# Separating semaphore waits from the LayerNorm statistics instructions on the Vector engine

A Trainium2 kernel in raw Bass, reviewed for correctness before it was run.

## The reference

~~~python
import numpy as np
import jax
import jax.numpy as jnp
def _softmax(x, axis=-1):
    return jax.nn.softmax(x, axis=axis)
def _gelu(x):
    return jax.nn.gelu(x, approximate=True)
def _silu(x):
    return jax.nn.silu(x)
def _sigmoid(x):
    return jax.nn.sigmoid(x)
def _layernorm(x, axis=-1, eps=1e-05):
    m = jnp.mean(x, axis=axis, keepdims=True)
    v = jnp.var(x, axis=axis, keepdims=True)
    return (x - m) / jnp.sqrt(v + eps)
def _scatter_add(tgt, idx, src, axis=0):
    return tgt.at[idx].add(src)
def _segment_sum(src, seg, n):
    return jax.ops.segment_sum(src, seg, n)
kernel_name = 'mk_decoder_preln_d1_seqx_r8_770497'
def setup_inputs(seed: int=0):
    np.random.seed(seed)
    _w = jnp.asarray
    def _rec_inputs():
        import jax
        import jax.numpy as jnp
        _rk = jax.random.key(seed)
        x = 7.22e-05 + 1 * jax.random.normal(jax.random.fold_in(_rk, 1), (32, 128, 128), jnp.float32)
        _lenS = 128 - jax.random.randint(jax.random.fold_in(_rk, 7), (32,), 0, max(1, 128 // 4) + 1, jnp.int32)
        _lenS2 = 128 - jax.random.randint(jax.random.fold_in(_rk, 8), (32,), 0, max(1, 128 // 4) + 1, jnp.int32)
        _ctx_1024P = jax.random.normal(jax.random.fold_in(_rk, 11), (32, 16, 128), jnp.float32)
        _ctx_1024c = jax.random.dirichlet(jax.random.fold_in(_rk, 511), 0.3 * jnp.ones((16,), jnp.float32), (32, 128))
        _ctx_1024t = jnp.einsum('bsk,bkd->bsd', _ctx_1024c, _ctx_1024P)
        _ctx_1024t = _ctx_1024t * jax.lax.rsqrt(jnp.mean(jnp.square(_ctx_1024t)) + 1e-12) * 0.953939
        ctx_1024 = 4.13588e-05 + 0.999923 * (_ctx_1024t + 0.3 * jax.random.normal(jax.random.fold_in(_rk, 611), (32, 128, 128), jnp.float32))
        _validS = jnp.arange(128)[None, :] < _lenS[:, None]
        _validS2 = jnp.arange(128)[None, :] < _lenS2[:, None]
        _causal = jnp.tril(jnp.ones((128, 128), dtype=bool))
        mask_BxSxS2_ik1 = jnp.where(jnp.broadcast_to(_validS2[:, None, :], (32, 128, 128)), 1, 0).astype(jnp.int32)
        return (x, ctx_1024, mask_BxSxS2_ik1)
    x, ctx_1024, mask_BxSxS2_ik1 = _rec_inputs()
    def _L0_attn_setup():
        import jax, jax.numpy as jnp
        import numpy as np
        B, L, D = (4, 512, 128)
        PHAZOR_SCALE_START = 32.0
        PHAZOR_SCALE_END = 2048.0
        key = jax.random.key(seed)
        ks = jax.random.split(key, 7)
        x = jax.random.normal(ks[0], (B, L, D), dtype=jnp.float32)
        phazor_init_re = jax.random.normal(ks[1], (D,), dtype=jnp.float32)
        phazor_init_im = jax.random.normal(ks[2], (D,), dtype=jnp.float32)
        phazor_angle = jax.random.normal(ks[3], (D,), dtype=jnp.float32)
        ln_minus_ln_phazor_abs = jax.random.normal(ks[4], (D,), dtype=jnp.float32)
        last_conv_re = jax.random.normal(ks[5], (D,), dtype=jnp.float32)
        last_conv_im = jax.random.normal(ks[6], (D,), dtype=jnp.float32)
        ln_phazor_scale = jnp.exp(jnp.linspace(np.log(1.0 / PHAZOR_SCALE_START), np.log(1.0 / PHAZOR_SCALE_END), D)).astype(jnp.float32)
        return {'x': x, 'phazor_init_re': phazor_init_re, 'phazor_init_im': phazor_init_im, 'phazor_angle': phazor_angle, 'ln_minus_ln_phazor_abs': ln_minus_ln_phazor_abs, 'last_conv_re': last_conv_re, 'last_conv_im': last_conv_im, 'ln_phazor_scale': ln_phazor_scale}
    _L0_attn_all = _L0_attn_setup()
    _L0_attn_in = {k: v for k, v in _L0_attn_all.items() if k in ('phazor_init_re', 'phazor_init_im', 'phazor_angle', 'ln_minus_ln_phazor_abs', 'last_conv_re', 'last_conv_im', 'ln_phazor_scale')}
    del _L0_attn_all
    def _L0_xattn_setup():
        import jax, jax.numpy as jnp
        import numpy as np
        H = 16
        D_MODEL = 128
        DK = D_MODEL // H
        NEG = -1000000000.0
        def _split_heads(x, B, S):
            return x.reshape(B, S, H, DK).transpose(0, 2, 1, 3)
        key = jax.random.key(seed)
        ks = jax.random.split(key, 13)
        B, S, D = (4, 256, D_MODEL)
        scale = 1.0 / np.sqrt(D)
        inp = {'q': jax.random.normal(ks[0], (B, S, D), jnp.float32), 'k': jax.random.normal(ks[1], (B, S, D), jnp.float32), 'v': jax.random.normal(ks[2], (B, S, D), jnp.float32), 'mask': jax.random.randint(ks[3], (B, S, S), 0, 2, jnp.int32), 'Wq': jax.random.normal(ks[4], (D, D), jnp.float32) * scale, 'bq': jnp.zeros((D,), jnp.float32), 'Wk': jax.random.normal(ks[5], (D, D), jnp.float32) * scale, 'bk': jnp.zeros((D,), jnp.float32), 'Wv': jax.random.normal(ks[6], (D, D), jnp.float32) * scale, 'bv': jnp.zeros((D,), jnp.float32), 'Wo': jax.random.normal(ks[7], (D, D), jnp.float32) * scale, 'bo': jnp.zeros((D,), jnp.float32)}
        return inp
    _L0_xattn_all = _L0_xattn_setup()
    _L0_xattn_in = {k: v for k, v in _L0_xattn_all.items() if k in ('Wq', 'bq', 'Wk', 'bk', 'Wv', 'bv', 'Wo', 'bo')}
    del _L0_xattn_all
    def _L0_ffn_setup():
        import jax, jax.numpy as jnp
        import numpy as np
        BLOCK = 16
        _GRID = jnp.array([0.0, 0.5, 1.0, 1.5, 2.0, 3.0, 4.0, 6.0], dtype=jnp.float32)
        _MID = jnp.array([0.25, 0.75, 1.25, 1.75, 2.5, 3.5, 5.0], dtype=jnp.float32)
        def fp4_quant_dequant(x):
            shape = x.shape
            xb = x.reshape(shape[:-1] + (shape[-1] // BLOCK, BLOCK))
            scale = jnp.max(jnp.abs(xb), axis=-1, keepdims=True) / 6.0
            scale = jnp.maximum(scale, jnp.float32(1e-12))
            xn = xb / scale
            idx = jnp.searchsorted(_MID, jnp.abs(xn))
            q = _GRID[idx] * jnp.sign(xn) * scale
            return q.reshape(shape)
        def fp4_linear(x, w):
            xq = fp4_quant_dequant(x)
            wq = fp4_quant_dequant(w)
            return jnp.einsum('bsk,nk->bsn', xq, wq)
        key = jax.random.key(seed)
        k1, k2, k3, k4 = jax.random.split(key, 4)
        H, I = (128, 352)
        x = jax.random.normal(k1, (4, 512, H), dtype=jnp.float32)
        w_gate = jax.random.normal(k2, (I, H), dtype=jnp.float32) * 0.02
        w_up = jax.random.normal(k3, (I, H), dtype=jnp.float32) * 0.02
        w_down = jax.random.normal(k4, (H, I), dtype=jnp.float32) * 0.02
        return {'x': x, 'w_gate': w_gate, 'w_up': w_up, 'w_down': w_down}
    _L0_ffn_all = _L0_ffn_setup()
    _L0_ffn_in = {k: v for k, v in _L0_ffn_all.items() if k in ('w_gate', 'w_up', 'w_down')}
    del _L0_ffn_all
    return {'x': x, 'ctx_1024': ctx_1024, 'mask_BxSxS2_ik1': mask_BxSxS2_ik1, 'L0_attn_phazor_init_re': _L0_attn_in['phazor_init_re'], 'L0_attn_phazor_init_im': _L0_attn_in['phazor_init_im'], 'L0_attn_phazor_angle': _L0_attn_in['phazor_angle'], 'L0_attn_ln_minus_ln_phazor_abs': _L0_attn_in['ln_minus_ln_phazor_abs'], 'L0_attn_last_conv_re': _L0_attn_in['last_conv_re'], 'L0_attn_last_conv_im': _L0_attn_in['last_conv_im'], 'L0_attn_ln_phazor_scale': _L0_attn_in['ln_phazor_scale'], 'L0_xattn_Wq': _L0_xattn_in['Wq'], 'L0_xattn_bq': _L0_xattn_in['bq'], 'L0_xattn_Wk': _L0_xattn_in['Wk'], 'L0_xattn_bk': _L0_xattn_in['bk'], 'L0_xattn_Wv': _L0_xattn_in['Wv'], 'L0_xattn_bv': _L0_xattn_in['bv'], 'L0_xattn_Wo': _L0_xattn_in['Wo'], 'L0_xattn_bo': _L0_xattn_in['bo'], 'L0_ffn_w_gate': _L0_ffn_in['w_gate'], 'L0_ffn_w_up': _L0_ffn_in['w_up'], 'L0_ffn_w_down': _L0_ffn_in['w_down']}
def reference(x, ctx_1024, mask_BxSxS2_ik1, L0_attn_phazor_init_re, L0_attn_phazor_init_im, L0_attn_phazor_angle, L0_attn_ln_minus_ln_phazor_abs, L0_attn_last_conv_re, L0_attn_last_conv_im, L0_attn_ln_phazor_scale, L0_xattn_Wq, L0_xattn_bq, L0_xattn_Wk, L0_xattn_bk, L0_xattn_Wv, L0_xattn_bv, L0_xattn_Wo, L0_xattn_bo, L0_ffn_w_gate, L0_ffn_w_up, L0_ffn_w_down):
    import jax
    import jax.numpy as jnp
    def _L0_attn_ref(x, phazor_init_re, phazor_init_im, phazor_angle, ln_minus_ln_phazor_abs, last_conv_re, last_conv_im, ln_phazor_scale):
        import jax, jax.numpy as jnp
        import numpy as np
        B, L, D = (4, 512, 128)
        PHAZOR_SCALE_START = 32.0
        PHAZOR_SCALE_END = 2048.0
        b, length, d = x.shape
        dtype = x.dtype
        xc = x.astype(jnp.complex64)
        decay = jnp.exp(ln_minus_ln_phazor_abs)
        phazor = jnp.exp((phazor_angle * 1j - decay) * ln_phazor_scale)
        t = jnp.arange(length, dtype=jnp.float32)[:, None]
        phazor_progression = phazor[None, :] ** t
        phazor_init = phazor_init_re + 1j * phazor_init_im
        filt = phazor_progression * phazor_init[None, :]
        filter_fft = jnp.fft.fft(filt, n=2 * length, axis=0)
        x_fft = jnp.fft.fft(xc, n=2 * length, axis=1)
        conv_filter_x = jnp.fft.ifft(filter_fft[None] * x_fft, axis=1)[:, :length]
        last_conv = (last_conv_re + 1j * last_conv_im)[None, None, :]
        conv_with_past = conv_filter_x + last_conv * phazor_progression[None] * phazor[None, None, :]
        gate = 1.0 - jnp.exp(-decay * ln_phazor_scale)
        y = conv_with_past * gate
        return y.real.astype(dtype)
    def _L0_xattn_ref(q, k, v, mask, Wq, bq, Wk, bk, Wv, bv, Wo, bo):
        import jax, jax.numpy as jnp
        import numpy as np
        H = 16
        D_MODEL = 128
        DK = D_MODEL // H
        NEG = -1000000000.0
        def _split_heads(x, B, S):
            return x.reshape(B, S, H, DK).transpose(0, 2, 1, 3)
        B, S, D = q.shape
        qh = _split_heads(q @ Wq.T + bq, B, S)
        kh = _split_heads(k @ Wk.T + bk, B, S)
        vh = _split_heads(v @ Wv.T + bv, B, S)
        scores = jnp.einsum('bhqd,bhkd->bhqk', qh, kh) / np.sqrt(DK)
        scores = jnp.where(mask[:, None, :, :] == 0, NEG, scores)
        attn = jax.nn.softmax(scores, axis=-1)
        out = jnp.einsum('bhqk,bhkd->bhqd', attn, vh)
        out = out.transpose(0, 2, 1, 3).reshape(B, S, D)
        return out @ Wo.T + bo
    def _L0_ffn_ref(x, w_gate, w_up, w_down):
        import jax, jax.numpy as jnp
        import numpy as np
        BLOCK = 16
        _GRID = jnp.array([0.0, 0.5, 1.0, 1.5, 2.0, 3.0, 4.0, 6.0], dtype=jnp.float32)
        _MID = jnp.array([0.25, 0.75, 1.25, 1.75, 2.5, 3.5, 5.0], dtype=jnp.float32)
        def fp4_quant_dequant(x):
            shape = x.shape
            xb = x.reshape(shape[:-1] + (shape[-1] // BLOCK, BLOCK))
            scale = jnp.max(jnp.abs(xb), axis=-1, keepdims=True) / 6.0
            scale = jnp.maximum(scale, jnp.float32(1e-12))
            xn = xb / scale
            idx = jnp.searchsorted(_MID, jnp.abs(xn))
            q = _GRID[idx] * jnp.sign(xn) * scale
            return q.reshape(shape)
        def fp4_linear(x, w):
            xq = fp4_quant_dequant(x)
            wq = fp4_quant_dequant(w)
            return jnp.einsum('bsk,nk->bsn', xq, wq)
        gate = fp4_linear(x, w_gate)
        y = fp4_linear(x, w_up)
        h = jax.nn.silu(gate) * y
        return fp4_linear(h, w_down)
    x = x + _L0_attn_ref(_layernorm(x, axis=-1), L0_attn_phazor_init_re, L0_attn_phazor_init_im, L0_attn_phazor_angle, L0_attn_ln_minus_ln_phazor_abs, L0_attn_last_conv_re, L0_attn_last_conv_im, L0_attn_ln_phazor_scale)
    x = x + _L0_xattn_ref(_layernorm(x, axis=-1), ctx_1024, ctx_1024, mask_BxSxS2_ik1, L0_xattn_Wq, L0_xattn_bq, L0_xattn_Wk, L0_xattn_bk, L0_xattn_Wv, L0_xattn_bv, L0_xattn_Wo, L0_xattn_bo)
    x = x + _L0_ffn_ref(_layernorm(x, axis=-1), L0_ffn_w_gate, L0_ffn_w_up, L0_ffn_w_down)
    return x
_drawn_inputs = setup_inputs
def setup_inputs(seed=0):
    import zlib
    import numpy as np
    out = dict(_drawn_inputs(seed))
    spreads = {'L0_xattn_bq': (0.0, 0.34),
     'L0_xattn_bk': (0.0, 0.8),
     'L0_xattn_bv': (0.0, 0.1),
     'L0_xattn_bo': (0.0, 0.1)}
    factors = {'L0_attn_phazor_init_im': 4.034,
     'L0_attn_phazor_angle': 3.798,
     'L0_attn_last_conv_re': 8.0,
     'L0_attn_last_conv_im': 8.0,
     'L0_ffn_w_gate': 6.531,
     'L0_ffn_w_up': 6.393,
     'L0_ffn_w_down': 6.41}
    for name, (base, spread) in spreads.items():
        noise = np.random.default_rng([zlib.crc32(name.encode()), seed]).standard_normal(out[name].shape)
        drawn = base * np.exp(spread * noise) if base else spread * noise
        out[name] = jnp.asarray(drawn.astype(out[name].dtype))
    for name, factor in factors.items():
        out[name] = (out[name] * factor).astype(out[name].dtype)
    return out
~~~

## The kernel before

This version passed the check below.

Parts that the change does not touch are left out, as marked.

~~~python
from contextlib import ExitStack
import concourse.bass as bass
from concourse import mybir
F32 = mybir.dt.float32
BF16 = mybir.dt.bfloat16
I32 = mybir.dt.int32
U32 = mybir.dt.uint32
ALU = mybir.AluOpType
ACT = mybir.ActivationFunctionType
AX_X = mybir.AxisListType.X
P = 128
EPS = 1e-5
BLOCK = 16
TINY_SCALE = 1e-12
MASKED = -float(2 ** 60)
TIE_DOWN = 1.0 + 2.0 ** -22
TWO_PI = 6.283185307179586
TURN = 6.283185
ROUND = 1.5 * 2.0 ** 23
EXPONENT_BITS = 0x7F800000
GRID_MAGIC = 1.5 * 2.0 ** 22
Q_PARTS = (0, 0, 0, 1, 1, 2)
K_PARTS = (0, 1, 2, 0, 1, 0)
def positive(eng, sem, value):
    if isinstance(value, int) and value <= 0:
        return
    eng.wait_ge(sem, value)
def build_decoder(nc, x, ctx_in, mask_in, init_re, init_im, angle, ln_abs, last_re, last_im, ln_scale,
                  Wq, bq, Wk, bk, Wv, bv, Wo, bo, w_gate, w_up, w_down, out):
    B, S, D = x.shape
    H, DK = 16, 8
    G = 4
    NG = H // G
    F = w_gate.shape[0]
    FT = [(c, min(P, F - c)) for c in range(0, F, P)]
    NT = len(FT)
    NC = len(Q_PARTS)
    KROWS = NC * DK
    MROWS = 2
    TAPS = S + 2
    CH = 16
    NCH = D // CH
    WB = (2 * NT * P + F) // BLOCK
    SCALE = DK ** -0.5
    ANGLES = 11
    STAGES = 9
    WFQ_AFTER = 5
    carry_at = [0]
    parts_dram = nc.dram_tensor("qk_parts", [2, 2, 3, P, S], BF16).ap()
    taps_dram = nc.dram_tensor("padded_taps", [D, 2 * S], F32).ap()
    with ExitStack() as stack:
        def sb(name, shape, dt=F32):
            return stack.enter_context(nc.sbuf_tensor(name, shape, dt))
        def sem(name):
            return stack.enter_context(nc.semaphore(name))
        bank = [stack.enter_context(nc.psum_tensor(f"bank{i}", [P, 512], F32)) for i in range(8)]
        X = sb("X", [P, B, D])
        XN1 = sb("XN1", [P, B, D])
        T = sb("T", [P, D, S])
        par = sb("par", [P, 7])
        col = sb("col", [P, 12])
        steps_i = sb("steps_i", [P, TAPS], I32)
        steps = sb("steps", [P, TAPS])
        ang = sb("ang", [P, 2, TAPS])
        rnd = sb("rnd", [P, 2, TAPS])
        wave = sb("wave", [P, 2, TAPS])
        mag = sb("mag", [P, TAPS])
        pw = sb("pw", [P, 2, TAPS])
        tmp = sb("tmp", [P, S])
        taps = sb("taps", [P, 2 * S])
        carry = sb("carry", [P, S])
        carryT = sb("carryT", [P, D])
        stat = sb("stat", [P, B, 6])
        MV = sb("MV", [P, B, 2])
        ROW_STAT = [sb(f"ROW_STAT{i}", [P, 4, 6]) for i in range(2)]
        ROW_MV = [sb(f"ROW_MV{i}", [P, 4, 2]) for i in range(2)]
        eps_row = sb("eps_row", [P, 2])
        neg_half = sb("neg_half", [P, B])
        IF = sb("IF", [P, P])
        IP = sb("IP", [P, P])
        zeros = sb("zeros", [P, S])
        FLIP = sb("FLIP", [P, P])
        IB = sb("IB", [P, P], BF16)
        W4 = sb("W4", [P, 4, D])
        WT = sb("WT", [P, 4, D])
        bqk = sb("bqk", [P, 2])
        bqk_dh = sb("bqk_dh", [P, 2])
        BV = sb("BV", [P, D])
        BO = sb("BO", [P, D])
        WF = sb("WF", [P, WB * BLOCK])
        WFQ = sb("WFQ", [P, WB * BLOCK])
        WGU = sb("WGU", [P, 2, F])
        WD = sb("WD", [P, NT, D])
        XN2 = [sb(f"XN2_{i}", [P, D]) for i in range(2)]
        CTX = [sb(f"CTX{i}", [P, D]) for i in range(2)]
        XCT = [sb(f"XCT{i}", [P, 2, S]) for i in range(2)]
        QF = [sb(f"QF{i}", [P, 2, S]) for i in range(2)]
        REST = sb("REST", [P, 2, S])
        PARTS = [sb(f"PARTS{i}", [P, 2, 3, S], BF16) for i in range(2)]
        QS = [sb(f"QS{i}", [P, H, S], BF16) for i in range(4)]
        KS = [sb(f"KS{i}", [P, H, S], BF16) for i in range(4)]
        VZ = [sb(f"VZ{i}", [P, NG, G, 64]) for i in range(4)]
        MI = [sb(f"MI{i}", [P, S], I32) for i in range(2)]
        MB = [sb(f"MB{i}", [P, S], BF16) for i in range(4)]
        NM = [sb(f"NM{i}", [P, H]) for i in range(2)]
        MS = [sb(f"MS{i}", [P, MROWS, H], BF16) for i in range(2)]
        MT = [sb(f"MT{i}", [MROWS * H, S], BF16) for i in range(2)]
        PT = [sb(f"PT{i}", [P, G * S]) for i in range(NG)]
        YC = PT[0:2]
        OT = [sb(f"OT{i}", [P, 2 * S]) for i in range(2)]
        RZ = sb("RZ", [P, H])
        ON = [sb(f"ON{i}", [P, D]) for i in range(2)]
        ONT = [sb(f"ONT{i}", [P, S]) for i in range(2)]
        NB = F // BLOCK
        NX = D // BLOCK
        freed = T[:].rearrange("p d s -> p (d s)")
        taken = [0]
        def again(width):
            taken[0] += width
            return freed[:, taken[0] - width:taken[0]]
        XN3 = [again(D) for i in range(2)]
        XQ = [again(D) for i in range(2)]
        XQT = [again(S) for i in range(2)]
        SG = [again(F) for i in range(2)]
        UP = [again(F) for i in range(2)]
        HH = [again(F) for i in range(2)]
        HQ = [again(F) for i in range(2)]
        HQT = [again(NT * S).rearrange("p (j s) -> p j s", j=NT) for i in range(2)]
        OUT = [again(D) for i in range(2)]
        class Quantiser:
            def __init__(self, allocate, width, copies):
                blocks = width // BLOCK
                self.max = allocate(blocks)
                self.nudged = allocate(blocks)
                self.inv = allocate(blocks)
                self.norm = allocate(width)
                self.power = allocate(width)
                self.magic = allocate(width)
                self.sum = allocate(width)
                self.scale = [allocate(blocks) for i in range(copies)]
                self.grid = [allocate(width) for i in range(copies)]
        q_w_scratch = sb("q_w_scratch", [P, 4 * (NT * P // BLOCK) + 5 * NT * P])
        w_taken = [0]
        def apart(width):
            w_taken[0] += width
            return q_w_scratch[:, w_taken[0] - width:w_taken[0]]
        q_w = Quantiser(apart, NT * P, 1)
        q_x = Quantiser(again, D, 2)
        q_h = Quantiser(again, F, 2)
        x_in = sem("x_in")
        par_in = sem("par_in")
        w4_in = sem("w4_in")
        bias_in = sem("bias_in")
        wf_in = sem("wf_in")
        pool_ready = sem("pool_ready")
        act_step = sem("act_step")
        dve_step = sem("dve_step")
        taps_ready = sem("taps_ready")
        taps_out = sem("taps_out")
        toeplitz_in = [sem(f"toeplitz_in{i}") for i in range(NCH)]
        setup_mm = sem("setup_mm")
        weights_ready = sem("weights_ready")
        wf_zeroed = sem("wf_zeroed")
        wfq_ready = sem("wfq_ready")
        xn1_ready = sem("xn1_ready")
        yc_ready = sem("yc_ready")
        conv_turned = sem("conv_turned")
        conv_done = sem("conv_done")
        conv_added = sem("conv_added")
        ctx_loaded = [sem(f"ctx_loaded{i}") for i in range(2)]
        mask_loaded = [sem(f"mask_loaded{i}") for i in range(2)]
        xn2_ready = sem("xn2_ready")
        bo_added = sem("bo_added")
        mb_ready = sem("mb_ready")
        xT_done = sem("xT_done")
        xct_ready = sem("xct_ready")
        proj_done = sem("proj_done")
        qf_ready = sem("qf_ready")
        v_ready = sem("v_ready")
        p1_ready = sem("p1_ready")
        rest_ready = sem("rest_ready")
        p2_ready = sem("p2_ready")
        p3_ready = sem("p3_ready")
        parts_out = [sem(f"parts_out{i}") for i in range(2)]
        qk_in = [sem(f"qk_in{i}") for i in range(4)]
        s_done = sem("s_done")
        max_done = sem("max_done")
        m1_ready = sem("m1_ready")
        m2_ready = sem("m2_ready")
        mT_done = sem("mT_done")
        mt_ready = sem("mt_ready")
        m_in = [sem(f"m_in{i}") for i in range(4)]
        st_done = sem("st_done")
        exp_done = sem("exp_done")
        pv_done = sem("pv_done")
        ot_ready = sem("ot_ready")
        oT_done = sem("oT_done")
        rz_ready = sem("rz_ready")
        on_ready = sem("on_ready")
        onT_done = sem("onT_done")
        ont_ready = sem("ont_ready")
        wo_done = sem("wo_done")
        x2_ready = sem("x2_ready")
        var1_ready = sem("var1_ready")
        rstd1_ready = sem("rstd1_ready")
        stat2_ready = sem("stat2_ready")
        stat3_ready = sem("stat3_ready")
        mv2_ready = sem("mv2_ready")
        mv3_ready = sem("mv3_ready")
        var2_ready = sem("var2_ready")
        var3_ready = sem("var3_ready")
        rstd2_ready = sem("rstd2_ready")
        rstd3_ready = sem("rstd3_ready")
        xn3_ready = sem("xn3_ready")
        w_stage = sem("w_stage")
        x_stage = sem("x_stage")
        h_stage = sem("h_stage")
        xq_ready = sem("xq_ready")
        xqT_done = sem("xqT_done")
        xqt_ready = sem("xqt_ready")
        gu_done = sem("gu_done")
        sg_ready = sem("sg_ready")
        up_ready = sem("up_ready")
        hh_ready = sem("hh_ready")
        hq_ready = sem("hq_ready")
        hT_done = sem("hT_done")
        hqt_ready = sem("hqt_ready")
        down_done = sem("down_done")
        out_ready = sem("out_ready")
        out_stored = [sem(f"out_stored{i}") for i in range(2)]
        def batch(i, k):
            return 4 * i + k
        def tile_of(i, k):
            return X[:, bass.ds(batch(i, k), 1), :].rearrange("p o d -> p (o d)")
        xT_ps = bank[4][:, 0:2 * S]
        mT_ps = bank[4][0:MROWS * H, 256:256 + S // 2].bitcast(BF16)
        q_ps, k_ps, v_ps = (bank[5][:, j * S:(j + 1) * S] for j in range(3))
# ... lines 238 to 242 left out
        FIRST, LAST = -3, B
# ... lines 244 to 265 left out
        def _(sp):
# ... lines 267 to 309 left out
            def gather(i, k):
# ... lines 311 to 317 left out
                for side, (dst, parts) in enumerate(((QS[k % 4], Q_PARTS), (KS[k % 4], K_PARTS))):
                    row = 0
                    while row < NC:
                        run = 1
                        rise = parts[row + 1] - parts[row] if row + 1 < NC else 0
                        if rise in (0, 1):
                            while row + run < NC and parts[row + run] - parts[row + run - 1] == rise:
# ... lines 325 to 348 left out
        def _(pool):
# ... lines 350 to 379 left out
            for slot in range(4):
                pool.affine_select(out=KS[slot][:], in_=KS[slot][:], pattern=[[0, H], [0, S]],
                                   compare_op=ALU.not_equal, fill=1.0, base=-KROWS - 1,
                                   channel_multiplier=1).then_inc(pool_ready, 1)
            def deviation(i, k, before):
                if not there(i, k):
                    return
                n = batch(i, k)
                pool.wait_ge(var2_ready if before else var3_ready, n + 1)
                v = MV[:, bass.ds(n, 1), 1:2].rearrange("p o d -> p (o d)")
                pool.tensor_tensor(v, v, neg_half[:, 0:1], ALU.pow)\
                    .then_inc(rstd2_ready if before else rstd3_ready, 1)
            def prepare(i, k):
                if not there(i, k):
# ... lines 394 to 502 left out
                positive(act, pv_done, 2 * n - 2 + g // 2 + 1)
                act.activation(PT[g][:], bank[2 + g % 2][:], ACT.Exp, scale=SCALE).then_inc(exp_done, 1)
            def take_o(i, k):
                if not there(i, k):
                    return
                n = batch(i, k)
                act.wait_ge(pv_done, 2 * n + 2)
                positive(act, oT_done, n - 1)
                act.activation(OT[k % 2][:], pv_ps, ACT.Identity).then_inc(ot_ready, 1)
            def take_on(i, k):
                if not there(i, k):
                    return
                n = batch(i, k)
                act.wait_ge(onT_done, n + 1)
                positive(act, wo_done, n - 1)
                act.activation(ONT[k % 2][:], onT_ps, ACT.Identity).then_inc(ont_ready, 1)
            def max_rows(i, k):
                if not there(i, k):
                    return
                act.wait_ge(mt_ready, batch(i, k) + 1)
                act.dma_start(QS[k % 4][KROWS:KROWS + MROWS], MT[k % 2][:]).then_inc(m_in[k % 4], 16)
            def step(i, t):
                take_o(i, t - 1)
                take_xT(i, t + 3)
                exps(i, t, 0)
                take_qk(i, t + 3)
                exps(i, t, 1)
                take_on(i, t - 1)
                exps(i, t, 2)
                exps(i, t, 3)
                max_rows(i, t + 1)
            attention(act, step)
            def ffn_step(i, t):
                if there(i, t + 2):
                    n, slot = batch(i, t + 2), (t + 2) % 2
                    act.wait_ge(xqT_done, n + 1)
                    positive(act, gu_done, n - 1)
                    act.activation(XQT[slot], bank[4][:, 0:S], ACT.Identity).then_inc(xqt_ready, 1)
                if there(i, t):
                    n, slot = batch(i, t), t % 2
                    act.wait_ge(hT_done, n + 1)
                    positive(act, down_done, n - 1)
                    act.activation(HQT[slot][:, 0:NT - 1, :], bank[5][:, 0:(NT - 1) * S], ACT.Identity)\
                        .then_inc(hqt_ready, 1)
                    rows = FT[-1][1]
                    act.activation(HQT[slot][0:rows, NT - 1, :], bank[5][0:rows, (NT - 1) * S:NT * S],
                                   ACT.Identity).then_inc(hqt_ready, 1)
                if there(i, t + 2):
                    n, slot = batch(i, t + 2), (t + 2) % 2
                    act.wait_ge(gu_done, n + 1)
                    positive(act, hh_ready, n - 1)
                    act.activation(SG[slot], bank[2 * slot][:, 0:F], ACT.Silu).then_inc(sg_ready, 1)
                    act.activation(UP[slot], bank[2 * slot + 1][:, 0:F], ACT.Identity)\
                        .then_inc(up_ready, 1)
                if there(i, t):
                    n, slot = batch(i, t), t % 2
                    act.wait_ge(down_done, n + 1)
                    positive(act, out_stored[slot], 16 * (2 * i + t // 2))
                    act.activation(OUT[slot], bank[6 + slot][:, 0:D], ACT.Identity).then_inc(out_ready, 1)
            feed_forward(act, ffn_step)
        @block.vector
        def _(dve):
            count = [0]
            def link(ins):
                count[0] += 1
                ins.then_inc(dve_step, 1)
                dve.wait_ge(dve_step, count[0])
            def rounded(dst, src):
                link(dve.tensor_scalar(dst, src, ROUND, ROUND, ALU.add, ALU.subtract))
            dve.memset(WF[:], 0.0).then_inc(wf_zeroed, 1)
            dve.memset(taps[:, S:2 * S], 0.0).then_inc(dve_step, 1)
            dve.memset(eps_row[:, 0:1], 0.0).then_inc(dve_step, 1)
            dve.memset(eps_row[:, 1:2], EPS).then_inc(dve_step, 1)
            count[0] = 3
            dve.wait_ge(act_step, 1)
            dve.wait_ge(pool_ready, 10)
            link(dve.scalar_tensor_tensor(col[:, 1:2], col[:, 0:1], -1.0, par[:, 6:7], ALU.mult, ALU.mult))
            link(dve.scalar_tensor_tensor(col[:, 5:6], par[:, 2:3], 1.0 / TWO_PI, par[:, 6:7],
                                          ALU.mult, ALU.mult))
            rounded(col[:, 6:7], col[:, 5:6])
            link(dve.tensor_tensor(col[:, 3:4], col[:, 5:6], col[:, 6:7], ALU.subtract))
            link(dve.tensor_scalar(ang[:, 1, :], steps[:], col[:, 3:4], None, ALU.mult))
            link(dve.tensor_scalar(ang[:, 0, :], ang[:, 1, :], 0.25, None, ALU.add))
            rounded(rnd[:], ang[:])
            link(dve.tensor_tensor(ang[:], ang[:], rnd[:], ALU.subtract))
            assert count[0] == ANGLES
            dve.wait_ge(act_step, 4)
            link(dve.tensor_scalar(col[:, 4:5], col[:, 2:3], -1.0, 1.0, ALU.mult, ALU.add))
            link(dve.tensor_tensor(pw[:], wave[:], mag[:].unsqueeze(1).broadcast_to([P, 2, TAPS]), ALU.mult))
            link(dve.tensor_scalar(tmp[:], pw[:, 1, 1:S + 1], par[:, 1:2], col[:, 4:5], ALU.mult, ALU.mult))
            link(dve.tensor_scalar(taps[:, 0:S], pw[:, 0, 1:S + 1], par[:, 0:1], col[:, 4:5],
                                   ALU.mult, ALU.mult))
            dve.tensor_tensor(taps[:, 0:S], taps[:, 0:S], tmp[:], ALU.subtract).then_inc(taps_ready, 1)
            dve.wait_ge(taps_ready, 1)
            link(dve.tensor_scalar(tmp[:], pw[:, 1, 0:S], par[:, 5:6], col[:, 4:5], ALU.mult, ALU.mult))
            link(dve.tensor_scalar(carry[:], pw[:, 0, 0:S], par[:, 4:5], col[:, 4:5], ALU.mult, ALU.mult))
            link(dve.tensor_tensor(carry[:], carry[:], tmp[:], ALU.subtract))
            carry_at[0] = count[0]
            dve.wait_ge(x_in, 16 * 4)
            for b in range(B):
                ins = dve.bn_stats(stat[:, b, :], X[:, b, :])
            link(ins)
            for b in range(B):
                ins = dve.bn_aggr(MV[:, b, :], stat[:, b, :])
            link(ins)
            dve.tensor_scalar(MV[:, :, 1], MV[:, :, 1], EPS, None, ALU.add).then_inc(var1_ready, 1)
            dve.wait_ge(rstd1_ready, 1)
            for b in range(B):
                ins = dve.tensor_scalar(XN1[:, b, :], X[:, b, :], MV[:, b, 0:1], MV[:, b, 1:2],
                                        ALU.subtract, ALU.mult)
            ins.then_inc(xn1_ready, 1)
            def quantise(stage, q, slot, src, width):
                blocks = width // BLOCK
                def b3(a):
                    return a.rearrange("p (b e) -> p b e", e=BLOCK)
                if stage == 0:
                    return dve.tensor_reduce(q.max[:, 0:blocks], b3(src), AX_X, ALU.max,
                                             apply_absolute_value=True)
                if stage == 1:
                    return dve.tensor_scalar(q.nudged[:, 0:blocks], q.max[:, 0:blocks], TIE_DOWN / 6.0,
                                             TINY_SCALE, ALU.mult, ALU.max)
                if stage == 2:
                    return dve.tensor_scalar(q.scale[slot][:, 0:blocks], q.max[:, 0:blocks], 1.0 / 6.0,
                                             TINY_SCALE, ALU.mult, ALU.max)
                if stage == 3:
                    return dve.reciprocal(q.inv[:, 0:blocks], q.nudged[:, 0:blocks])
                if stage == 4:
                    return dve.tensor_tensor(b3(q.norm[:, 0:width]), b3(src),
                                             q.inv[:, 0:blocks].unsqueeze(2).broadcast_to([P, blocks, BLOCK]),
                                             ALU.mult)
                if stage == 5:
                    return dve.tensor_scalar(q.power[:, 0:width].bitcast(U32), q.norm[:, 0:width].bitcast(U32),
                                             EXPONENT_BITS, None, ALU.bitwise_and)
                if stage == 6:
                    return dve.tensor_scalar(q.magic[:, 0:width], q.power[:, 0:width], 1.0, GRID_MAGIC,
                                             ALU.max, ALU.mult)
                if stage == 7:
                    return dve.tensor_tensor(q.sum[:, 0:width], q.norm[:, 0:width], q.magic[:, 0:width],
                                             ALU.add)
                return dve.tensor_tensor(q.grid[slot][:, 0:width], q.sum[:, 0:width], q.magic[:, 0:width],
                                         ALU.subtract)
            dve.wait_ge(wf_in, 16 * (2 * NT + 1))
            for j, width in enumerate((NT * P, NT * P, F)):
                part = slice(j * NT * P, j * NT * P + width)
                blocks = width // BLOCK
                for stage in range(STAGES):
                    if stage > 0:
                        dve.wait_ge(w_stage, STAGES * j + stage)
                    quantise(stage, q_w, 0, WF[:, part], width).then_inc(w_stage, 1)
                dve.wait_ge(w_stage, STAGES * (j + 1))
                dve.tensor_tensor(WFQ[:, part].rearrange("p (b e) -> p b e", e=BLOCK),
                                  q_w.grid[0][:, 0:width].rearrange("p (b e) -> p b e", e=BLOCK),
                                  q_w.scale[0][:, 0:blocks].unsqueeze(2).broadcast_to([P, blocks, BLOCK]),
                                  ALU.mult).then_inc(wfq_ready, 1)
            for c in range(NCH):
                dve.wait_ge(conv_turned, c + 1)
                xc = X[:, :, c * CH:(c + 1) * CH]
                dve.tensor_tensor(xc, xc, bank[4 + c % 2][:].rearrange("p (d b) -> p b d", b=B), ALU.add)\
                    .then_inc(conv_added, 1)
            dve.wait_ge(conv_added, NCH)
            def moments(i, k, before):
                if not there(i, k):
                    return
                if not before:
                    dve.wait_ge(x2_ready, batch(i, k) + 1)
                dve.bn_stats(ROW_STAT[before][:, k % 4, :], tile_of(i, k))\
                    .then_inc(stat2_ready if before else stat3_ready, 1)
            def mean(i, k, before):
                if not there(i, k):
                    return
                dve.wait_ge(stat2_ready if before else stat3_ready, batch(i, k) + 1)
                dve.bn_aggr(ROW_MV[before][:, k % 4, :], ROW_STAT[before][:, k % 4, :])\
                    .then_inc(mv2_ready if before else mv3_ready, 1)
            def variance(i, k, before):
                if not there(i, k):
                    return
                n = batch(i, k)
                dve.wait_ge(mv2_ready if before else mv3_ready, n + 1)
                dve.tensor_tensor(MV[:, bass.ds(n, 1), :].rearrange("p o d -> p (o d)"),
                                  ROW_MV[before][:, k % 4, :], eps_row[:], ALU.add)\
                    .then_inc(var2_ready if before else var3_ready, 1)
            def norm2(i, k):
                if not there(i, k):
                    return
                n = batch(i, k)
                dve.wait_ge(rstd2_ready, n + 1)
                positive(dve, xT_done, n - 1)
                dve.tensor_scalar(XN2[k % 2][:], tile_of(i, k), MV[:, bass.ds(n, 1), 0:1].rearrange("p o d -> p (o d)"),
                                  MV[:, bass.ds(n, 1), 1:2].rearrange("p o d -> p (o d)"), ALU.subtract, ALU.mult).then_inc(xn2_ready, 1)
            def first_part(i, k):
                if not there(i, k):
                    return
                n = batch(i, k)
                dve.wait_ge(qf_ready, 2 * (n + 1))
                positive(dve, pv_done, 2 * (n - 3))
                vz = VZ[k % 4][:]
                dst = bass.AP(tensor=vz.tensor, offset=vz.offset,
                              ap=[list(vz.ap[0]), [G * 64, NG], [64 + DK, G], [1, DK]])
                dve.tensor_tensor(dst, v_ps.rearrange("p (g j d) -> p g j d", g=NG, j=G),
                                  BV[:].rearrange("p (g j d) -> p g j d", g=NG, j=G), ALU.add)\
                    .then_inc(v_ready, 1)
                positive(dve, parts_out[k % 2], 16 * (2 * i + k // 2))
                dve.tensor_copy(PARTS[k % 2][:, :, 0, :], QF[k % 2][:]).then_inc(p1_ready, 1)
            def mask_bias(i, k):
                if not there(i, k):
                    return
                n = batch(i, k)
                dve.wait_ge(mask_loaded[k % 2], 16 * (2 * i + k // 2 + 1))
                positive(dve, st_done, NG * (n - 3))
                dve.tensor_scalar(MB[k % 4][:], MI[k % 2][:], 0, MASKED, ALU.is_equal, ALU.mult)\
                    .then_inc(mb_ready, 1)
            def maxima(i, k, g):
                if not there(i, k):
                    return
                n = batch(i, k)
                dve.wait_ge(s_done, NG * n + g + 1)
                if g == 0:
                    positive(dve, m2_ready, n - 1)
                dve.tensor_reduce(NM[k % 2][:, G * g:G * (g + 1)],
                                  bank[g % 2][:].rearrange("p (h s) -> p h s", h=G), AX_X, ALU.max,
                                  negate=True).then_inc(max_done, 1)
            def max_parts(i, k):
                if not there(i, k):
                    return
                n = batch(i, k)
                dve.wait_ge(max_done, NG * (n + 1))
                positive(dve, mT_done, n - 1)
                dve.tensor_copy(MS[k % 2][:, 0, :], NM[k % 2][:]).then_inc(m1_ready, 1)
                dve.wait_ge(m1_ready, n + 1)
                dve.tensor_tensor(MS[k % 2][:, 1, :], NM[k % 2][:], MS[k % 2][:, 0, :],
                                  ALU.subtract).then_inc(m2_ready, 1)
            def take_mT(i, k):
                if not there(i, k):
                    return
                n = batch(i, k)
                dve.wait_ge(mT_done, n + 1)
                positive(dve, m_in[(k - 2) % 4], 16 * (i + (k - 2) // 4 + 1))
                dve.tensor_copy(MT[k % 2][:], mT_ps).then_inc(mt_ready, 1)
            def normalise(i, k):
                if not there(i, k):
                    return
                n = batch(i, k)
                dve.wait_ge(oT_done, n + 1)
                o4 = oT_ps.rearrange("p (g z h d) -> p g z h d", g=NG, z=2, h=G)
                dve.reciprocal(RZ[:].rearrange("p (g h) -> p g h", g=NG), o4[:, :, 1, :, 0])\
                    .then_inc(rz_ready, 1)
                dve.wait_ge(rz_ready, n + 1)
                positive(dve, onT_done, n - 1)
                dve.tensor_tensor(ON[k % 2][:].rearrange("p (g h d) -> p g h d", g=NG, h=G),
                                  o4[:, :, 0, :, :],
                                  RZ[:].rearrange("p (g h) -> p g h", g=NG).unsqueeze(3)
                                  .broadcast_to([P, NG, G, DK]), ALU.mult).then_inc(on_ready, 1)
            def residual(i, k):
                if not there(i, k):
                    return
                n = batch(i, k)
                dve.wait_ge(wo_done, n + 1)
                dve.wait_ge(bo_added, n + 1)
                dve.tensor_tensor(tile_of(i, k), wo_ps, tile_of(i, k), ALU.add).then_inc(x2_ready, 1)
            def step(i, t):
                maxima(i, t + 1, 0)
                moments(i, t + 5, True)
                mean(i, t - 2, False)
                maxima(i, t + 1, 1)
                mean(i, t + 5, True)
                normalise(i, t - 1)
                variance(i, t - 2, False)
                first_part(i, t + 3)
                maxima(i, t + 1, 2)
                variance(i, t + 5, True)
                mask_bias(i, t + 3)
                maxima(i, t + 1, 3)
                max_parts(i, t + 1)
                norm2(i, t + 4)
                take_mT(i, t + 1)
                residual(i, t - 1)
                moments(i, t - 1, False)
            for n in range(2):
                moments(0, n, True)
                mean(0, n, True)
                variance(0, n, True)
            norm2(0, 0)
            attention(dve, step)
            mean(0, B - 1, False)
            variance(0, B - 1, False)
            def ffn_step(i, t):
                x_too, h_too = there(i, t + 3), there(i, t + 1)
                nx, x_slot = batch(i, t + 3), (t + 3) % 2
                nh, h_slot = batch(i, t + 1), (t + 1) % 2
                if x_too:
                    dve.wait_ge(rstd3_ready, nx + 1)
                    dve.tensor_scalar(XN3[x_slot], tile_of(i, t + 3),
                                      MV[:, bass.ds(nx, 1), 0:1].rearrange("p o d -> p (o d)"),
                                      MV[:, bass.ds(nx, 1), 1:2].rearrange("p o d -> p (o d)"), ALU.subtract, ALU.mult).then_inc(xn3_ready, 1)
                    dve.wait_ge(xn3_ready, nx + 1)
                    positive(dve, xq_ready, nx - 1)
                if h_too:
                    dve.wait_ge(hh_ready, nh + 1)
                    positive(dve, hq_ready, nh - 1)
                for stage in range(STAGES):
                    if x_too:
                        if stage > 0:
                            dve.wait_ge(x_stage, STAGES * nx + stage)
                        quantise(stage, q_x, x_slot, XN3[x_slot], D).then_inc(x_stage, 1)
                    if h_too:
                        if stage > 0:
                            dve.wait_ge(h_stage, STAGES * nh + stage)
                        quantise(stage, q_h, h_slot, HH[h_slot], F).then_inc(h_stage, 1)
            feed_forward(dve, ffn_step)
        @block.tensor
        def _(pe):
            pe.wait_ge(pool_ready, 10)
            pe.wait_ge(w4_in, 16 * 4)
            for j in range(4):
                mm = pe.transpose(bank[4][:, j * D:(j + 1) * D], W4[:, j, :], IF[:])
            mm.then_inc(setup_mm, 1)
            pe.wait_ge(bias_in, 16 * 4)
            pe.matmul(bank[5][:, 0:2], IP[:], bqk[:],
                      start=True, stop=True).then_inc(setup_mm, 1)
            pe.wait_ge(dve_step, carry_at[0])
            pe.transpose(bank[6][:, 0:D], carry[:], IF[:]).then_inc(setup_mm, 1)
            pe.wait_ge(weights_ready, 5)
            pe.wait_ge(xn1_ready, 1)
            def turn_conv(c):
                acc = bank[4 + c % 2]
                if c >= 2:
                    pe.wait_ge(conv_added, c - 1)
                pe.matmul(acc[:], FLIP[:],
                          carryT[:, c * CH:(c + 1) * CH].unsqueeze(2).broadcast_to([P, CH, B]),
                          start=True, stop=False, skip_group_check=True)
                pe.wait_ge(yc_ready, c + 1)
# ... lines 834 to 919 left out
            def turn_max(i, k):
# ... lines 921 to 923 left out
                pe.wait_ge(m2_ready, n + 1)
                pe.wait_ge(xct_ready, min(n + 3, B) if isinstance(n, int) else n + 3)
                pe.transpose(mT_ps, MS[k % 2][:].rearrange("p c h -> p (c h)"), IB[:]).then_inc(mT_done, 1)
            def weigh_v(i, k, r):
# ... lines 928 to 941 left out
            def turn_o(i, k):
# ... lines 943 to 945 left out
                pe.wait_ge(ot_ready, n + 1)
                positive(pe, x2_ready, n)
                for r in range(2):
                    mm = pe.transpose(oT_ps[:, r * S:(r + 1) * S], OT[k % 2][:, r * S:(r + 1) * S], IF[:])
# ... lines 950 to 979 left out
            attention(pe, step)
            pe.wait_ge(x2_ready, B)
            def ffn_step(i, t):
                if there(i, t + 2):
# ... lines 984 to 1012 left out
_INS = ['x', 'ctx_1024', 'mask_BxSxS2_ik1', 'L0_attn_phazor_init_re', 'L0_attn_phazor_init_im',
# ... lines 1014 to 1017 left out
_OUTS = [((32, 128, 128), 'float32')]
def kernel(**inputs):
# ... lines 1020 to 1025 left out
    for name in _INS:
        a = _np.ascontiguousarray(inputs[name])
        arrays[f"in_{name}_dram"] = a
        args.append(nc.dram_tensor(f"in_{name}_dram", a.shape, _mybir.dt.from_np(a.dtype), kind="ExternalInput").ap())
    for i, (shape, dtype) in enumerate(_OUTS):
        dt = _mybir.dt.from_np(_np.dtype(dtype))
        args.append(nc.dram_tensor(f"out_{i}_dram", shape, dt, kind="ExternalOutput").ap())
# ... lines 1033 to 1037 left out
~~~

## The change

The change keeps the waits before `bn_stats` and `bn_aggr` off those instructions in the second and third LayerNorm. A helper `wait_apart` performs the same wait and then issues a one-column `memset` into a scratch tensor that nothing reads. The statistics instruction therefore follows a short Vector instruction instead of following the wait directly. Results and cross-engine synchronisation are meant to stay the same.

~~~diff
--- before.py
+++ after.py
@@ -73,8 +73,9 @@
         stat = sb("stat", [P, B, 6])
         MV = sb("MV", [P, B, 2])
         ROW_STAT = [sb(f"ROW_STAT{i}", [P, 4, 6]) for i in range(2)]
         ROW_MV = [sb(f"ROW_MV{i}", [P, 4, 2]) for i in range(2)]
+        unused = sb("unused", [P, 1])
         eps_row = sb("eps_row", [P, 2])
         neg_half = sb("neg_half", [P, B])
         IF = sb("IF", [P, P])
         IP = sb("IP", [P, P])
@@ -659,19 +660,22 @@
                 xc = X[:, :, c * CH:(c + 1) * CH]
                 dve.tensor_tensor(xc, xc, bank[4 + c % 2][:].rearrange("p (d b) -> p b d", b=B), ALU.add)\
                     .then_inc(conv_added, 1)
             dve.wait_ge(conv_added, NCH)
+            def wait_apart(sem, value):
+                dve.wait_ge(sem, value)
+                dve.memset(unused[:], 0.0)
             def moments(i, k, before):
                 if not there(i, k):
                     return
                 if not before:
-                    dve.wait_ge(x2_ready, batch(i, k) + 1)
+                    wait_apart(x2_ready, batch(i, k) + 1)
                 dve.bn_stats(ROW_STAT[before][:, k % 4, :], tile_of(i, k))\
                     .then_inc(stat2_ready if before else stat3_ready, 1)
             def mean(i, k, before):
                 if not there(i, k):
                     return
-                dve.wait_ge(stat2_ready if before else stat3_ready, batch(i, k) + 1)
+                wait_apart(stat2_ready if before else stat3_ready, batch(i, k) + 1)
                 dve.bn_aggr(ROW_MV[before][:, k % 4, :], ROW_STAT[before][:, k % 4, :])\
                     .then_inc(mv2_ready if before else mv3_ready, 1)
             def variance(i, k, before):
                 if not there(i, k):
~~~

## The check

The check is the build for the chip, then a run in the instruction-level simulator with its race detector on. The run must end, and the outputs must be finite and agree with the reference within bounds. The ways it can end:

A. it passes
B. a data race: two accesses to the same memory (SBUF, PSUM or DRAM) that nothing orders, a PSUM bank conflict among them
C. a semaphore race: a wait that different increments can meet, or an increment or clear that is not ordered with a wait and can change what the wait sees
D. deadlock or hang: instructions wait on each other for ever, whether the build finds the cycle, the simulator stops, or the run times out
E. NaN or inf turns up in an output or on the way
F. wrong values: finite, but they differ from the reference by more than the check allows
G. a read of memory that was never written or still holds another tile's data, or an access out of bounds
H. the build refuses the kernel: no space, an operand or instruction that the hardware rules do not allow, or a check of the builder such as low-precision accumulation
I. the chip stops the program with an error

## The review, before the run

**What is new.** The change adds one SBUF tensor, `unused` of shape [128, 1], and one Vector instruction, `dve.memset(unused[:], 0.0)`. That memset runs in `mean` (both norms) and in `moments(..., False)`. No semaphore, increment or wait value changes.

**Semaphore counts.** `wait_apart` passes the same semaphore and threshold that the old `wait_ge` used. The memset has no `then_inc`, so `stat2_ready`, `stat3_ready`, `x2_ready`, `mv2_ready` and `mv3_ready` still rise by one per batch. Nothing waits on the memset, so no new wait cycle appears. C and D are closed.

**Existing data.** The memset sits between a wait and its consumer in one in-order stream. `bn_stats` and `bn_aggr` therefore still follow the wait that protects `X`, `ROW_STAT` and `ROW_MV`. No operand of theirs changes, so the values cannot move. `unused` is never read, so no unwritten bytes are exposed.

**Space and legality.** The visible tensors add up to about 211,450 bytes per partition. The largest are `T` at 65,536 and `X`, `XN1`, `QS`, `KS` and `VZ` at 16,384 each. The Trainium skill's SBUF page gives about 208 KiB usable, which is 212,992 bytes. Four more bytes fit, even padded to 32. If later tensors shift by 4 bytes, every fp32 and bf16 operand stays element aligned. A one-column fp32 memset is already used for `eps_row`.

**Ordering of `unused` with itself.** Every call writes the same four bytes per partition, and only Vector touches them. Two successive memsets are ordered by semaphore only if Vector, between them, waits, directly or through another engine's increment, for something it issued at or after the first.

- Prologue: `mean(0, n, True)` is followed by `variance`, which waits on `mv2_ready`. The `bn_aggr` after the memset raises it, so this pair is ordered.
- `moments(i, t - 1, False)` to the next trip's `mean(i, t - 2, False)`: the latter waits on `stat3_ready`, raised by the `bn_stats` after the earlier memset. This pair is ordered.
- `mean(i, t + 5, True)` to `moments(i, t - 1, False)`: `variance(i, t + 5, True)` waits on `mv2_ready` between them. This pair is ordered.
- `mean(i, t - 2, False)` to `mean(i, t + 5, True)`: this is the doubtful pair.

Take t = 2. The order is `moments` of batch 7 (`stat2_ready` becomes 8), then `mean` of batch 0 (wait `stat3_ready` 1, memset A, `bn_aggr`). Next comes `maxima(i, t + 1, 1)`, and then `mean` of batch 7 (wait `stat2_ready` 8, memset B).

The increment to 8 comes from a `bn_stats` issued before A, so it says nothing about A. The wait inside `maxima` is on `s_done` from Tensor. Between A and that wait Vector raises only `mv3_ready`, on which only Vector's own `variance` waits. The `variance(i, t - 2, False)` that would cover A comes after B. A and B are therefore two writes to the same bytes with only program order between them, in every steady trip where both batches exist.

**Does program order suffice?** The Trainium skill's Vector page says the pipeline flush does not make a same-engine read after write safe. It does not speak of write after write. The result would be zero either way, so only the race detector could object.

The old code leans towards such accesses needing order. `dve.wait_ge(taps_ready, 1)` stands before `tmp` is overwritten. `positive(dve, m2_ready, n - 1)` guards `NM` against Vector's own earlier reads. `RZ`, `ROW_STAT` and the quantiser scratch are all covered by a wait on a later Vector completion. No visible old pair of overlapping Vector accesses relies on program order alone.

**Least trusted place:** the single `unused` tensor shared by the two `mean` calls of one `step`. If the detector accepts in-order writes by one engine, everything else passes.

A 0.43, B 0.51, C 0.01, D 0.01, E 0.005, F 0.01, G 0.005, H 0.015, I 0.005.

Forecast: B

## The result

The version failed with a data race.

~~~text
RaceCondition: Single-core race (core 0)
WRITE(unused) without proper synchronization with prior op WRITE(unused) which is DVE instruction #233, but this WRITE is only synchronized with DVE instructions through #232.
Prior Instruction I-1983 : DVE Memset wait:S[stat3_ready]>=1 out=[dt.float32@unused_set:[[1, 128], [1, 1]]] mode=Const constant=0 
Current Instruction I-1988 : DVE Memset wait:S[stat2_ready]>=8 out=[dt.float32@unused_set:[[1, 128], [1, 1]]] mode=Const constant=0 
~~~

## The repair

A later version passed the same check. Against the failing version:

~~~diff
--- before.py
+++ after.py
@@ -68,19 +68,18 @@
         pw = sb("pw", [P, 2, TAPS])
         tmp = sb("tmp", [P, S])
         taps = sb("taps", [P, 2 * S])
         carry = sb("carry", [P, S])
         carryT = sb("carryT", [P, D])
         stat = sb("stat", [P, B, 6])
         MV = sb("MV", [P, B, 2])
         ROW_STAT = [sb(f"ROW_STAT{i}", [P, 4, 6]) for i in range(2)]
         ROW_MV = [sb(f"ROW_MV{i}", [P, 4, 2]) for i in range(2)]
-        unused = sb("unused", [P, 1])
         eps_row = sb("eps_row", [P, 2])
         neg_half = sb("neg_half", [P, B])
         IF = sb("IF", [P, P])
         IP = sb("IP", [P, P])
         zeros = sb("zeros", [P, S])
         FLIP = sb("FLIP", [P, P])
         IB = sb("IB", [P, P], BF16)
         W4 = sb("W4", [P, 4, D])
         WT = sb("WT", [P, 4, D])
@@ -655,32 +654,32 @@
                                   q_w.grid[0][:, 0:width].rearrange("p (b e) -> p b e", e=BLOCK),
                                   q_w.scale[0][:, 0:blocks].unsqueeze(2).broadcast_to([P, blocks, BLOCK]),
                                   ALU.mult).then_inc(wfq_ready, 1)
             for c in range(NCH):
                 dve.wait_ge(conv_turned, c + 1)
                 xc = X[:, :, c * CH:(c + 1) * CH]
                 dve.tensor_tensor(xc, xc, bank[4 + c % 2][:].rearrange("p (d b) -> p b d", b=B), ALU.add)\
                     .then_inc(conv_added, 1)
             dve.wait_ge(conv_added, NCH)
-            def wait_apart(sem, value):
-                dve.wait_ge(sem, value)
-                dve.memset(unused[:], 0.0)
+            def wait_residual(i, k):
+                if there(i, k):
+                    dve.wait_ge(x2_ready, batch(i, k) + 1)
+            def wait_moments(i, k, before):
+                if there(i, k):
+                    dve.wait_ge(stat2_ready if before else stat3_ready, batch(i, k) + 1)
             def moments(i, k, before):
                 if not there(i, k):
                     return
-                if not before:
-                    wait_apart(x2_ready, batch(i, k) + 1)
                 dve.bn_stats(ROW_STAT[before][:, k % 4, :], tile_of(i, k))\
                     .then_inc(stat2_ready if before else stat3_ready, 1)
             def mean(i, k, before):
                 if not there(i, k):
                     return
-                wait_apart(stat2_ready if before else stat3_ready, batch(i, k) + 1)
                 dve.bn_aggr(ROW_MV[before][:, k % 4, :], ROW_STAT[before][:, k % 4, :])\
                     .then_inc(mv2_ready if before else mv3_ready, 1)
             def variance(i, k, before):
                 if not there(i, k):
                     return
                 n = batch(i, k)
                 dve.wait_ge(mv2_ready if before else mv3_ready, n + 1)
                 dve.tensor_tensor(MV[:, bass.ds(n, 1), :].rearrange("p o d -> p (o d)"),
                                   ROW_MV[before][:, k % 4, :], eps_row[:], ALU.add)\
@@ -760,39 +759,44 @@
                 if not there(i, k):
                     return
                 n = batch(i, k)
                 dve.wait_ge(wo_done, n + 1)
                 dve.wait_ge(bo_added, n + 1)
                 dve.tensor_tensor(tile_of(i, k), wo_ps, tile_of(i, k), ALU.add).then_inc(x2_ready, 1)
             def step(i, t):
                 maxima(i, t + 1, 0)
                 moments(i, t + 5, True)
+                wait_moments(i, t - 2, False)
+                maxima(i, t + 1, 1)
                 mean(i, t - 2, False)
-                maxima(i, t + 1, 1)
+                wait_moments(i, t + 5, True)
+                normalise(i, t - 1)
                 mean(i, t + 5, True)
-                normalise(i, t - 1)
                 variance(i, t - 2, False)
                 first_part(i, t + 3)
                 maxima(i, t + 1, 2)
                 variance(i, t + 5, True)
                 mask_bias(i, t + 3)
                 maxima(i, t + 1, 3)
                 max_parts(i, t + 1)
                 norm2(i, t + 4)
+                residual(i, t - 1)
+                wait_residual(i, t - 1)
                 take_mT(i, t + 1)
-                residual(i, t - 1)
                 moments(i, t - 1, False)
             for n in range(2):
                 moments(0, n, True)
+                wait_moments(0, n, True)
                 mean(0, n, True)
                 variance(0, n, True)
             norm2(0, 0)
             attention(dve, step)
+            wait_moments(0, B - 1, False)
             mean(0, B - 1, False)
             variance(0, B - 1, False)
             def ffn_step(i, t):
                 x_too, h_too = there(i, t + 3), there(i, t + 1)
                 nx, x_slot = batch(i, t + 3), (t + 3) % 2
                 nh, h_slot = batch(i, t + 1), (t + 1) % 2
                 if x_too:
                     dve.wait_ge(rstd3_ready, nx + 1)
                     dve.tensor_scalar(XN3[x_slot], tile_of(i, t + 3),
~~~

## Which parts matter

Each of these was run through the same check:

- only the part of the repair at lines 670 to 677 (from `if not before:`) of the failing version: failed with a data race ("RaceCondition: Single-core race (core 0) / READ(ROW_STAT1) without proper synchronization with prior op WRITE(ROW_STAT1) which is DVE instruction #156, but this READ is only synchronized with DVE instructions through #155. / Prior Instruction I-1835 : DVE BNStats wait:S[conv_added]>=8 out=[dt.float32@ROW_STAT1_set:[[24, 128], [1, 6]]] in=[dt.float32@X_set:[[4096, 128], [1, 128]]]  update:S[stat2_ready]++1")
- the repair without its part at lines 77 to 77 (from `unused = sb("unused", [P, 1])`) of the failing version: passed the check
- the repair without its part at lines 769 to 772 (from `mean(i, t - 2, False)`) of the failing version: failed with a data race ("RaceCondition: Single-core race (core 0) / READ(ROW_STAT1) without proper synchronization with prior op WRITE(ROW_STAT1) which is DVE instruction #163, but this READ is only synchronized with DVE instructions through #160. / Prior Instruction I-1847 : DVE BNStats out=[dt.float32@ROW_STAT1_set+12:[[24, 128], [1, 6]]] in=[dt.float32@X_set+256:[[4096, 128], [1, 128]]]  update:S[stat2_ready]++1")
- the repair without its part at lines 781 to 782 (from `take_mT(i, t + 1)`) of the failing version: failed with a data race ("RaceCondition: Single-core race (core 0) / READ(X) without proper synchronization with prior op WRITE(X) which is DVE instruction #221, but this READ is only synchronized with DVE instructions through #218. / Prior Instruction I-1967 : DVE TensorTensor wait:S[bo_added]>=1 out=[dt.float32@X_set:[[4096, 128], [1, 128]]] in=[dt.float32@bank7_set+384:[[512, 128], [1, 128]], dt.float32@X_set:[[4096, 128], [1, 128]]] op=AluOpType.add  update:S[x2_ready]++1")
- the repair without its part at lines 786 to 790 (from `mean(0, n, True)`) of the failing version: failed with a data race ("RaceCondition: Single-core race (core 0) / READ(ROW_STAT1) without proper synchronization with prior op WRITE(ROW_STAT1) which is DVE instruction #156, but this READ is only synchronized with DVE instructions through #155. / Prior Instruction I-1835 : DVE BNStats wait:S[conv_added]>=8 out=[dt.float32@ROW_STAT1_set:[[24, 128], [1, 6]]] in=[dt.float32@X_set:[[4096, 128], [1, 128]]]  update:S[stat2_ready]++1")

## Why

**The fault.** All calls of `wait_apart` write the same scratch column with `dve.memset(unused[:], 0.0)`, and the memset has no `then_inc`. Two calls within one `step` are not ordered by any semaphore.

The code order in `step` is `moments(i, t + 5, True)`, `mean(i, t - 2, False)`, `maxima(i, t + 1, 1)`, `mean(i, t + 5, True)`. The message names waits `stat3_ready>=1` and `stat2_ready>=8`. With `batch(i, k) + 1` as threshold, these are batch 0 after attention and batch 7 before it. Both give 4i + t = 2, the first trip in which the two `mean` calls both do work.

In that trip the Vector engine issues:

1. `bn_stats` for batch 7, which raises `stat2_ready` to 8.
2. The memset that carries the wait `stat3_ready>=1`. This is the prior write, #233.
3. `bn_aggr` for batch 0, which raises `mv3_ready`.
4. The reduction in `maxima(i, t + 1, 1)`, behind a wait on `s_done`.
5. The memset that carries the wait `stat2_ready>=8`. This is the current write.

The increment that meets `stat2_ready>=8` belongs to step 1, the instruction just before #233. That is why the tool says the second write is "only synchronized with DVE instructions through #232". The wait that would cover #233 is on `mv3_ready`, in `variance(i, t - 2, False)`, and it comes after step 5. The detector does not take the Vector engine's program order as ordering two writes.

The other successive pairs are ordered. `variance(i, t + 5, True)` waits on `mv2_ready` before the memset in `moments(i, t - 1, False)`. The next trip's `mean(i, t - 2, False)` waits on `stat3_ready`, which the `bn_stats` after that memset raised.

**The repair.** It removes both calls of `wait_apart`, and with them every write to `unused`. This cures the race, because the conflicting accesses no longer exist. Deleting the declaration of `unused` has nothing to do with it: the repair without that line's removal passed.

Removing the calls also removes the waits inside them. Run alone, the edit from `if not before:` failed with a read of `ROW_STAT1` against the first prologue `bn_stats`. The rest puts those waits back through `wait_moments` and `wait_residual`, with other real work between wait and consumer where such work exists. Three edits were left out in turn, and each run failed:

- Without the edit in `step` from `mean(i, t - 2, False)`, the run failed on `ROW_STAT1` at offset 12, the row of `k % 4 == 2`.
- Without the edit from `take_mT(i, t + 1)`, it failed on `X`: the message names the write by `residual`, and by the code the next read of that row is `bn_stats`.
- Without the edit from `mean(0, n, True)`, it failed on `ROW_STAT1` in the prologue.

**Not settled.** Each failing run printed one race, and the last edit above holds both waits, so `wait_moments(0, B - 1, False)` was not tested apart from the prologue wait. Nor do the runs separate the move of `residual` ahead of `take_mT`, or the reordering around `maxima` and `normalise`, from the waits added beside them.

A smaller cure may be one scratch tensor per value of `before`. Within each value a wait on `mv2_ready`, `mv3_ready` or `stat3_ready` stands between successive memsets. Not run.

## On a chip

This was not run on a chip. Both memsets write 0.0 to bytes that no instruction reads, so neither order of landing can change a result. This rests on the code; the Trainium skill's page on VectorE perf modes warns of unsynchronised same-engine reads after writes and does not treat write after write.

## The review in hindsight

The forecast was right, and the tool named the pair the review had singled out. The deciding step was to list successive writes to `unused` and ask, for each, whether Vector waits in between for something it issued at or after the first. That left `mean(i, t - 2, False)` against `mean(i, t + 5, True)`. The review worked the pair at t = 2 with the same thresholds, 1 and 8. Its sentence "The increment to 8 comes from a `bn_stats` issued before A, so it says nothing about A" is what the tool's "through #232" says.

The 0.43 left on A rested on one open point: whether the detector accepts in-order writes by one engine. The review's evidence was that old code guards `tmp`, `NM` and `RZ` with waits on Vector's own completions. The run settles it against acceptance for the Vector engine.

## What to carry to other kernels

A scratch tensor that nothing reads is still a buffer to the race detector: list its successive writes and find a wait or an explicit drain that covers each earlier one, even when they all come from the Vector engine. When an engine waits on its own increment, the wait says nothing about what that engine issued after the instruction that made the increment, so check where that instruction stands relative to the earlier write. When a helper holding a wait is removed, put the wait back at every call site; leaving out any of three such edits here produced a new race.
